# A change to a kernel

A Trainium2 kernel in raw Bass. Each change is traced through the code before it is run; then its result is given, and at the end why.

## The inputs

From the reference program:

~~~python
kernel_name = 'mk_vit_tower_cls_d1_tok_img768_r4_34ed23'
~~~

The reference program's inputs, by name, type and shape:

~~~text
x: float32 [16, 128, 128, 3]
cls_tok: float32 [1, 1, 192]
L0_tok_W: float32 [768, 192]
L0_tok_b: float32 [192]
L0_attn_Wq: float32 [12, 192, 16]
L0_attn_Wk: float32 [12, 192, 16]
L0_attn_Wv: float32 [12, 192, 16]
L0_attn_bq: float32 [12, 16]
L0_attn_bk: float32 [12, 16]
L0_attn_bv: float32 [12, 16]
L0_attn_Wo: float32 [192, 192]
L0_attn_bo: float32 [192]
L0_ffn_slot_params: float32 [192, 8, 4]
L0_ffn_scale: float32 []
L0_ffn_W_down: float32 [8, 192, 24]
L0_ffn_b_down: float32 [8, 24]
L0_ffn_W_up: float32 [8, 24, 192]
L0_ffn_b_up: float32 [8, 192]
~~~

## The kernel

This version passes the check below. Parts that the changes do not touch are left out, as marked.

~~~python
from contextlib import ExitStack
import concourse.bass as bass
from concourse import mybir
F32 = mybir.dt.float32
BF16 = mybir.dt.bfloat16
ALU = mybir.AluOpType
ACT = mybir.ActivationFunctionType
AX = mybir.AxisListType
B, NPATCH, D, PIX = 16, 64, 192, 768
HEADS, HD = 12, 16
TOK = NPATCH + 1
EXPERTS, SLOTS, HID = 8, 4, 24
NS = EXPERTS * SLOTS
PAIRS = B // 2
KC = 2
DC = D // KC
PC = PIX // 128
# ... lines 18 to 23 left out
GROUPS = B // 4
EARLY_IMAGES = B - 4
# ... lines 26 to 29 left out
MASKED = -1e30
# ... lines 31 to 41 left out
def vit_tower_kernel(nc, xt, wtok, pack_a, pack_b, pack_c, out_tok, out_cls):
    with ExitStack() as ctx:
        def sb(name, shape, dt=F32):
            return ctx.enter_context(nc.sbuf_tensor(name, shape, dt))
        def sem(name):
            return ctx.enter_context(nc.semaphore(name))
        ident = sb("ident", [128, 128])
        ident_b = sb("ident_b", [128, 128], BF16)
        causal = sb("causal", [128, HC, TOK], BF16)
        slot_mask = sb("slot_mask", [64, 129], BF16)
        head_mask = sb("head_mask", [DC, HC])
        cls_head_mask = sb("cls_head_mask", [HEADS, HP, VW])
        cls_row_mask = sb("cls_row_mask", [128, GROUPS, B])
        powers = sb("powers", [128, 3])
        halves = sb("halves", [DC, KC, SLOTS])
        wt = sb("wt", [128, PC, D])
        pa = sb("pa", [128, width(FIELDS_A)])
        pb = sb("pb", [DC, width(FIELDS_B)])
# ... lines 60 to 65 left out
        cls_in, b_tok, b_o, b_v = field("cls"), field("btok"), field("bo"), field("bv")
# ... lines 67 to 76 left out
        slot_ss = sb("slot_ss", [DC, KC, SLOTS])
# ... lines 78 to 81 left out
        h_tok = sb("h_tok", [128, D])
# ... lines 83 to 86 left out
        ln1_t = sb("ln1_t", [DC, KC, 2, TOK])
# ... lines 88 to 98 left out
        ctx_n = sb("ctx_n", [128, D])
        ctx_t = sb("ctx_t", [DC, KC, 128])
        ln2_bn = sb("ln2_bn", [128, 6])
# ... lines 102 to 107 stand in the diff
        c_sum = sb("c_sum", [128, 1])
        c_inv = sb("c_inv", [128, 1])
        comb = sb("comb", [128, 2, 2, NS])
# ... lines 111 to 114 left out
        disp = sb("disp", [64, 129])
        disp_t = sb("disp_t", [128, 64])
        disp_cls = sb("disp_cls", [64, 64])
        h_all = sb("h_all", [128, PAIRS, D])
        comb_t = sb("comb_t", [128, PAIRS, 128])
# ... lines 120 to 124 left out
        c_rstd = sb("c_rstd", [64, 2])
        cls_ln = sb("cls_ln", [64, D])
        cls_ln_t = sb("cls_ln_t", [DC, KC, 64])
        cls_v = sb("cls_v", [64, D])
        cls_v_heads = sb("cls_v_heads", [HEADS, HP, VW])
        cls_v_t = sb("cls_v_t", [DC, KC, 64])
# ... lines 131 to 133 left out
        c2_s = sb("c2_s", [64, 7])
        cls_xn = sb("cls_xn", [64, D])
        cls_xn_t = sb("cls_xn_t", [DC, KC, 64])
# ... lines 137 to 145 left out
        bank = [ctx.enter_context(nc.psum_tensor(f"bank{i}", [128, 512], F32)) for i in (4, 5, 6, 7)]
        s_ps = ctx.enter_context(nc.psum_tensor("s_ps", [128, KC, 512], F32))
        pt_ps = ctx.enter_context(nc.psum_tensor("pt_ps", [128, 2, 512], F32))
# ... lines 149 to 158 stand in the diff
        idle_ready, cls_values, cls_bo, cls_xn_col, slot_inv_ready = (sem(n) for n in (
            "idle_ready", "cls_values", "cls_bo", "cls_xn_col", "slot_inv_ready"))
        (tok_done, ln1t_done, qk_done, v_done, s_done, pta_done, ptb_done, pv_done, ot_done, wo_done, xnt_done,
         ll_done, dc_done, xx_done) = (sem(n) for n in (
             "tok_done", "ln1t_done", "qk_done", "v_done", "s_done", "pta_done", "ptb_done", "pv_done", "ot_done",
             "wo_done", "xnt_done", "ll_done", "dc_done", "xx_done"))
        (h_ready, hbo_ready, ln1_step, ln1t_ready, q_ready, k_ready, km_act_ready, km_dve_ready, v_ready, smax_ready, ssub_ready,
         probs_ready, pta_ready, ptb_ready, pinv_ready, ctx_ready, ctxt_ready, h1_ready, ln2_step, xnt_ready,
         cmax_ready, cexp_ready, cinv_ready, comb_ready, dmax_ready, dexp_ready, dinv_ready, disp_ready,
         dcls_ready, dispt_ready, combt_ready, slots_ready) = (sem(n) for n in (
# ... lines 169 to 174 left out
        passed = sem("passed")
        hid_done, hid_ready, ys_done, ys_ready, y_done, y_ready, yc_done, yc_ready, out_sp, out_act = (sem(n) for n in (
            "hid_done", "hid_ready", "ys_done", "ys_ready", "y_done", "y_ready", "yc_done", "yc_ready",
# ... lines 178 to 184 stand in the diff
                 + [f"norm2_{i}" for i in range(1, LN2_STEPS)]
                 + "xn xn_turned xn_t logits max exp inv comb comb_turned comb_t".split())
        CLS = {name: i + 1 for i, name in enumerate(names)}
        def has(eng, s, n):
            if not isinstance(n, int) or n > 0:
                eng.wait_ge(s, n)
        def settled(eng):
            eng.sem_inc(passed, 1)
        def capped(n):
            return min(n, PAIRS) if isinstance(n, int) else n
        def all_slots(eng, run):
# ... lines 196 to 202 stand in the diff
        PC_PARTS = [slice(0, PC // 2), slice(PC // 2, PC)]
        block = ctx.enter_context(nc.Block())
        @block.sync
        def _(sp):
            for i, part in enumerate(PC_PARTS):
                sp.dma_start(wt[:, part, :], wtok[:, part, :]).then_inc(in_wt[i], 16)
            sp.dma_start(xt_next[:, :, :], xt[1]).then_inc(in_next, 16)
            sp.dma_start(pb[:, :], pack_b).then_inc(in_b, 16)
# ... lines 211 to 214 left out
            for first, end in ((0, 3), (3, PAIRS - 2), (PAIRS - 1, PAIRS)):
                sp.wait_ge(y_ready, end)
                sp.dma_start(out_tok[:, first:end, :], h_all[:, first:end, :]).then_inc(out_sp, 16)
# ... lines 218 to 221 left out
        def _(pool):
            made = [0]
            def then(instruction):
                made[0] += 1
                instruction.then_inc(const_a, 1)
                pool.wait_ge(const_a, made[0])
            def keep(tile, compare, fill, base, pattern, channel):
                then(pool.affine_select(out=tile, in_=tile, compare_op=compare, fill=fill, base=base,
                                        pattern=pattern, channel_multiplier=channel))
# ... lines 231 to 239 left out
            then(pool.memset(causal[:, :, :], 0.0))
            for b in range(2):
                keep(causal[64 * b:64 * b + 64], ALU.is_ge, MASKED, 1, [[0, HC], [-1, TOK]], 1)
            then(pool.memset(cls_head_mask[:, :, :], 1.0))
# ... lines 244 to 288 stand in the diff
            def two_transposes(dst, src, rows):
                for kc in range(KC):
                    last = tr(dst[0:DC, kc * rows:(kc + 1) * rows], src[0:rows, kc * DC:(kc + 1) * DC],
                              ident[0:rows, 0:rows])
                return last
# ... lines 294 to 297 left out
            def keep_clock(n, bank):
                for _ in range(n):
                    mm(bank[:, 0:2 * 128], idle[:, 0:128], idle[:, :], start=True, stop=True)
            def cls_part(result):
                if result == "ln_turned":
                    pe.wait_ge(cls_step, CLS["ln"])
                    two_transposes(cls_ps, cls_ln, 64).then_inc(cls_step, 1)
                if result == "v_ps":
                    pe.wait_ge(in_b, 16)
                    pe.wait_ge(cls_step, CLS["ln_t"])
                    two_chunks(cls_ps[0:64, 0:D], lambda k: cls_ln_t[:, k, :], lambda k: w_v[:, k, :])\
                        .then_inc(cls_step, 1)
                if result == "v_turned":
                    pe.wait_ge(cls_step, CLS["v_heads"])
                    two_transposes(cls_ps, cls_v, 64).then_inc(cls_step, 1)
                if result == "wo_ps":
                    pe.wait_ge(in_c, 16)
                    pe.wait_ge(cls_step, CLS["v_t"])
                    two_chunks(cls_ps[0:64, 0:D], lambda k: cls_v_t[:, k, :], lambda k: w_o[:, k, :])\
                        .then_inc(cls_step, 1)
                if result == "xn_turned":
                    pe.wait_ge(cls_step, CLS["xn"])
                    pe.wait_ge(q_ready, 2)
                    two_transposes(qx_ps, cls_xn, 64).then_inc(cls_step, 1)
# ... lines 322 to 324 left out
                if result == "comb_turned":
                    pe.wait_ge(cls_step, CLS["comb"])
                    tr(cls_end_ps[:, 0:64], cc[:, :, :].rearrange("p b s -> p (b s)"), ident[0:64, 0:64])\
                        .then_inc(cls_step, 1)
            def queries_and_keys(p):
# ... lines 330 to 333 left out
                for m in range(KC):
                    q_rhs = lambda k: ln1_t[:, k, :, 1:TOK]
                    k_rhs = lambda k: ln1_t[:, k, :, :]
                    two_chunks(qx_ps[0:DC, m * 128:(m + 1) * 128], lambda k: w_q[:, k, m * DC:(m + 1) * DC], q_rhs)
# ... lines 338 to 349 stand in the diff
                    for i, part in enumerate(PC_PARTS):
# ... lines 351 to 357 stand in the diff
                two_chunks(vm_ps[0:64, 0:D], lambda k: ln1_t[:, k, 0, 1:TOK], lambda k: w_v[:, k, :])
                two_chunks(vm_ps[64:128, 0:D], lambda k: ln1_t[:, k, 1, 1:TOK], lambda k: w_v[:, k, :])\
                    .then_inc(v_done, 1)
            def scores(p, m, early):
                if m == 0:
                    if early and p == 0:
                        pe.wait_ge(const_a, CAUSAL)
                    pe.wait_ge(q_ready, p + 1)
# ... lines 366 to 376 left out
            def turn_probs(p):
# ... lines 378 to 387 left out
            def context(p, early):
# ... lines 389 to 396 left out
                for i in range(HP):
                    for b in range(2):
                        last = mm(o_ps[64 * b:64 * b + 64, i * VW:(i + 1) * VW],
                                  probs_t[:, i, 64 * b:64 * b + 64], v_pairs[:, b, i, :],
                                  start=False, stop=True, skip_group_check=True)
# ... lines 402 to 408 stand in the diff
            def turn_norm1(p):
                pe.wait_ge(ln1_step, LN1_STEPS * (p + 1))
                has(pe, ctx_ready, p - 1)
                two_transposes(o_ps, ln1, 128).then_inc(ln1t_done, 1)
            def projection(p):
# ... lines 414 to 423 stand in the diff
                if early and p == 0:
                    pe.wait_ge(cls_xn_col, 1)
                    pe.wait_ge(const_a, SLOT_MASK)
                    pe.wait_ge(slot_step, SLOT_STEPS)
                two_chunks(kl_ps[:, 0:NS], lambda k: xn_t[:, k, 0:128], lambda k: slot_dirs[:, k, 0, :])
                mm(kl_ps[0:64, 64:64 + 129], ident_b[0:64, 0:64], slot_mask[:, :], start=True, stop=False)
                two_chunks(kl_ps[0:64, 64:64 + 129],
                           lambda k: slot_dirs[:, k, :, :].rearrange("p b s -> p (b s)"),
                           lambda k: xn_t[:, k, :], first=False).then_inc(ll_done, 1)
            def turn_weights(p):
                pe.wait_ge(disp_ready, p + 1)
                pe.wait_ge(comb_ready, p + 1)
# ... lines 436 to 447 stand in the diff
                last.then_inc(xx_done, 1)
            def slot(t, there):
                early = isinstance(t, int)
                if early and t == 1:
# ... lines 452 to 508 stand in the diff
                    at = g * 64 + images.start * SLOTS
                    last = two_chunks(hid_ps[32 * j:32 * j + 32, at:at + len(images) * SLOTS],
                                      lambda k: w_down[:, k, n, :],
                                      lambda k: slots_t[:, k, images.start:images.stop, n * SLOTS:(n + 1) * SLOTS])
                last.then_inc(hid_done, 1)
            def slot_outputs(c):
                for g in range(NG):
                    if c == GROUPS - 1:
                        pe.wait_ge(hid_ready, EXPERTS + 4 * (g + 1))
                    last = mm(ys_bank[c][:, 0:D],
                              hidden[:, g, 4 * c:4 * c + 4, :, :].rearrange("p b e s -> p (b e s)"),
                              w_up[:, g, :], start=g == 0, stop=g == NG - 1)
                last.then_inc(ys_done, 1)
            def token_outputs(p):
# ... lines 523 to 528 left out
                mm(y_bank[p % 3][:, 0:D], comb_t[half, p, :], y_slots[half, p // 2, :], start=True, stop=True)\
                    .then_inc(y_done, 1)
            def cls_outputs(c):
                pe.wait_ge(ys_ready, c + 1)
# ... lines 533 to 572 stand in the diff
            slot_outputs(GROUPS - 1)
            keep_clock(WAIT_BIAS, qx_ps)
# ... lines 575 to 578 left out
        def _(dve):
            dve.memset(table[:, :], 0.0)
            dve.memset(idle[:, :], 0.0).then_inc(idle_ready, 1)
            dve.memset(v_pairs[:, :, :, :], 0.0).then_inc(slot_step, 1)
            dve.memset(comb[:, :, :, :], 0.0).then_inc(slot_step, 1)
            dve.memset(hidden[:, :, :, :, :], 0.0).then_inc(hidden_zero, 1)
# ... lines 585 to 597 stand in the diff
            def cls_value():
                dve.wait_ge(cls_step, CLS["v_ps"])
                dve.tensor_tensor(cls_v[:, :], cls_ps[0:64, 0:D], b_v[0:64], ALU.add).then_inc(cls_step, 1)
                dve.wait_ge(cls_step, CLS["v"])
                dve.tensor_copy(cls_v_heads[:, :, 0:2 * HD], cls_v[0:HEADS].rearrange("h (p w) -> h p w", p=HP))\
                   .then_inc(cls_step, 1)
                dve.wait_ge(cls_step, CLS["v_heads"])
                dve.wait_ge(const_a, CLS_HEADS)
# ... lines 606 to 609 left out
            def norm2_variance(bn, mv, s, src, step, base):
# ... lines 611 to 617 left out
                dve.tensor_scalar(s[:, 1:2], mv[:, 1:2], float(D), None, ALU.mult).then_inc(step, 1)
            def norm2_scaled(mv, s, src, dst, step, base):
                dve.wait_ge(step, base + 4)
                dve.tensor_scalar(s[:, 4:5], s[:, 2:3], L2_EPS, s[:, 3:4], ALU.mult, ALU.add).then_inc(step, 1)
                dve.wait_ge(step, base + 5)
                dve.reciprocal(s[:, 5:6], s[:, 4:5]).then_inc(step, 1)
                dve.wait_ge(step, base + 6)
                dve.tensor_scalar(dst, src, mv[:, 0:1], s[:, 5:6], ALU.subtract, ALU.mult).then_inc(step, 1)
            def cls_output():
                dve.wait_ge(cls_step, CLS["wo_ps"])
                dve.tensor_tensor(cls_h[:, :], cls_ps[0:64, 0:D], b_o[0:64], ALU.add).then_inc(cls_bo, 1)
                dve.wait_ge(cls_bo, 1)
                dve.tensor_tensor(cls_h[:, :], cls_h[:, :], cls_in[0:64], ALU.add).then_inc(cls_step, 1)
                dve.wait_ge(cls_step, CLS["h"])
                norm2_variance(c2_bn, c2_mv, c2_s, cls_h[:, :], cls_step, CLS["h"])
            def cls_norm2():
                norm2_scaled(c2_mv, c2_s, cls_h[:, :], cls_xn[:, :], cls_step, CLS["h"])
# ... lines 635 to 650 left out
            def slot_directions():
# ... lines 652 to 654 left out
                dve.tensor_reduce(slot_ss[:, :, :], slot_sq[:, :, :].rearrange("d k (n s) -> d k s n", s=SLOTS),
                                  AX.X, ALU.add).then_inc(slot_step, 1)
                dve.wait_ge(slot_step, 7)
                dve.tensor_scalar(slot_ss[:, :, :], slot_ss[:, :, :], L2_EPS, None, ALU.add).then_inc(slot_step, 1)
                dve.wait_ge(slot_step, 8)
                dve.reciprocal(slot_inv[:, :, :], slot_ss[:, :, :]).then_inc(slot_step, 1)
                dve.wait_ge(slot_step, 9)
# ... lines 662 to 670 left out
                last.then_inc(slot_step, 1)
            def largest_scores(p):
# ... lines 673 to 676 left out
                for m in range(KC):
                    dve.wait_ge(smax_ready, KC * p + m + 1)
                    has(dve, probs_ready, KC * (p - 1) + m + 1)
                    dve.tensor_tensor(
# ... lines 681 to 694 stand in the diff
                if early and p == 0:
                    dve.wait_ge(const_a, HEAD_MASK)
                for h in range(ACT_HEADS, HC):
                    last = dve.tensor_scalar(k_heads[:, :, :, h, :],
# ... lines 699 to 709 stand in the diff
                settled(dve)
                dve.bn_aggr(ln1_mv[:, :], ln1_bn[:, :]).then_inc(ln1_step, 1)
                dve.wait_ge(ln1_step, LN1_STEPS * p + 2)
                dve.tensor_scalar(ln1_rstd[:, 0:1], ln1_mv[:, 1:2], LN_EPS, None, ALU.add).then_inc(ln1_step, 1)
            def norm1(p):
                dve.wait_ge(ln1_step, LN1_STEPS * p + 4)
                has(dve, ln1t_done, p)
                dve.tensor_scalar(ln1[:, :], h_tok[:, :], ln1_mv[:, 0:1], ln1_rstd[:, 1:2],
                                  ALU.subtract, ALU.mult).then_inc(ln1_step, 1)
            def largest_logits(p):
                dve.wait_ge(ll_done, p + 1)
                has(dve, cexp_ready, p)
                has(dve, dexp_ready, p)
                dve.tensor_reduce(c_max[:, :], kl_ps[:, 0:NS], AX.X, ALU.max, negate=True).then_inc(cmax_ready, 1)
                dve.tensor_reduce(d_max[:, :], kl_ps[0:64, 64:64 + 129], AX.X, ALU.max, negate=True)\
                   .then_inc(dmax_ready, 1)
            def normalise_context(p):
# ... lines 727 to 732 left out
                dve.tensor_tensor(
# ... lines 734 to 736 left out
                    ALU.mult).then_inc(ctx_ready, 1)
            def routing_weights(p):
# ... lines 739 to 751 left out
                dve.tensor_scalar(disp[:, :], d_exp[:, :], d_inv[:, 0:1], None, ALU.mult).then_inc(disp_ready, 1)
            def spread_values(p):
                dve.wait_ge(v_done, p + 1)
                has(dve, pv_done, p)
                for b in range(2):
                    rows = slice(64 * b, 64 * b + 64)
                    for e in range(2):
                        head = lambda x: x[rows].rearrange("p (i e d) -> p e i d", e=2, d=HD)[:, e]
                        last = dve.tensor_tensor(v_pairs[64 * e:64 * e + 64, b, :, HD * e:HD * e + HD],
                                                 head(vm_ps[:, 0:D]), head(b_v), ALU.add)
# ... lines 762 to 821 stand in the diff
                token_residual(p)
            dve.wait_ge(yc_done, 1)
            dve.tensor_tensor(cls_out[:, :], yc_ps[0:B, 0:D], cls_h[0:B, :], ALU.add).then_inc(yc_ready, 1)
        @block.scalar
        def _(act):
            for i, part in enumerate(PC_PARTS):
                act.dma_start(xt_first[:, part, :], xt[0, :, part, :]).then_inc(in_first[i], 16)
            act.dma_start(pa[:, :], pack_a).then_inc(in_a, 16)
            def load_table(function):
                act.wait_ge(idle_ready, 1)
                act.activation(table[:, :], table[:, :], function)
            def halves_of(ps, n):
                return ps[0:DC, 0:2 * n].rearrange("p (k r) -> p k r", k=KC)
            def exponentials(p):
# ... lines 836 to 843 left out
            def queries(p):
                act.wait_ge(qk_done, p + 1)
                has(act, s_done, KC * p)
                for m in range(KC):
                    last = act.activation(q_t[:, m, :], qx_ps[0:DC, m * 128:(m + 1) * 128], ACT.Identity,
                                          bias=b_q[0:DC, m:m + 1])
                last.then_inc(q_ready, 1)
            def keys(p):
                has(act, km_dve_ready, p)
                for m in range(KC):
                    last = act.activation(k_t[:, m, :], kl_ps[0:DC, m * 2 * TOK:(m + 1) * 2 * TOK], ACT.Identity,
                                          bias=b_k[0:DC, m:m + 1])
                last.then_inc(k_ready, 1)
            def spread_keys(p, early):
# ... lines 858 to 865 left out
            def turned_norm2(p):
                act.wait_ge(xnt_done, p + 1)
                has(act, ll_done, p)
                act.activation(xn_t[:, :, 0:128], halves_of(qx_ps, 128), ACT.Copy).then_inc(xnt_ready, 1)
            def turned_probs(p):
                act.wait_ge(pta_done, p + 1)
                has(act, pv_done, p)
                turned = pt_ps[:, :, 0:HPC * 128].rearrange("p m (i q) -> p m i q", i=HPC)
                act.activation(probs_t[:, 0:HPC, :], turned[:, 0], ACT.Copy).then_inc(pta_ready, 1)
                act.wait_ge(ptb_done, p + 1)
                act.activation(probs_cls_t[:, :], pt_ps[0:HEADS, 1, HPC * 128:(HPC + 1) * 128], ACT.Copy)
                act.activation(probs_t[:, HPC:HP, :], turned[:, 1], ACT.Copy).then_inc(ptb_ready, 1)
            def routing(p):
# ... lines 879 to 886 left out
            def turned_weights(p):
                act.wait_ge(dc_done, p + 1)
                has(act, xx_done, p)
                act.activation(disp_t[:, :], qx_ps[:, 0:64], ACT.Copy).then_inc(dispt_ready, 1)
                act.activation(comb_t[:, p, :], qx_ps[:, 128:256], ACT.Copy).then_inc(combt_ready, 1)
            def turned_context(p, bank):
                act.wait_ge(ot_done, p + 1)
                has(act, wo_done, p)
                act.activation(ctx_t[:, :, :], halves_of(bank, 128), ACT.Copy).then_inc(ctxt_ready, 1)
            def turned_norm1(p):
                act.wait_ge(ln1t_done, p + 1)
                has(act, v_done, p)
                for k in range(KC):
                    last = act.activation(ln1_t[:, k, :, 1:TOK],
                                          o_ps[0:DC, k * 128:(k + 1) * 128].rearrange("p (b r) -> p b r", b=2),
                                          ACT.Copy)
                last.then_inc(ln1t_ready, 1)
            def slot_inputs(p):
                act.wait_ge(xx_done, p + 1)
# ... lines 906 to 945 stand in the diff
                    rows = slice(32 * j, 32 * j + 32)
                    at = g * 64 + images.start * SLOTS
# ... lines 948 to 953 stand in the diff
            turned_norm2(PAIRS - 2)
# ... lines 955 to 967 stand in the diff
            load_table(ACT.Gelu)
            turned_weights(PAIRS - 1)
            slot_inputs(PAIRS - 1)
# ... lines 971 to 973 left out
            act.dma_start(out_tok[:, PAIRS - 2, :], h_all[:, PAIRS - 2, :]).then_inc(out_act, 16)
# ... lines 975 to 983 left out
def kernel(**inputs):
# ... lines 985 to 991 left out
    wt = a["tok_W"].reshape(PC, 128, D).transpose(1, 0, 2)
# ... lines 993 to 1027 left out
~~~

## The check

Each version is built for the chip and then run in the instruction-level simulator with its race detector on. The run must end, and the outputs must be finite and agree with the reference within bounds. A version can fail by a data race, a semaphore race, a deadlock, NaN or inf, wrong values, a read of memory that it has not written, or a refusal by the build. The simulator fills memory that was never written with NaN and refuses most reads of bytes that still belong to an earlier tile.

## Change 1, to the kernel above

~~~diff
--- before.py
+++ after.py
@@ -102,6 +102,7 @@
         ln2_mv = sb("ln2_mv", [128, 2])
         ln2_s = sb("ln2_s", [128, 7])
         xn = sb("xn", [128, D])
+        xn_last = sb("xn_last", [128, D])
         xn_t = sb("xn_t", [DC, KC, 129])
         c_max = sb("c_max", [128, 1])
         c_exp = sb("c_exp", [128, NS])
@@ -149,10 +150,12 @@
         qx_ps, kl_ps, vm_ps, o_ps = bank
         cls_ps = pt_ps[:, 0, :]
         cls_end_ps = s_ps[:, 1, :]
+        tok_first_ps, tok_second_ps = vm_ps, s_ps[:, 0, :]
         hid_ps = s_ps[:, 0, :]
         ys_bank = [s_ps[:, 1, :], pt_ps[:, 0, :], pt_ps[:, 1, :], vm_ps]
         y_bank = [o_ps, pt_ps[:, 0, :], pt_ps[:, 1, :]]
         yc_ps = s_ps[:, 1, :]
+        last_context_ps = pt_ps[:, 0, :]
         in_next, in_a, in_b, in_c = (sem(n) for n in ("in_next", "in_a", "in_b", "in_c"))
         in_first, in_wt = [sem("in_first_0"), sem("in_first_1")], [sem("in_wt_0"), sem("in_wt_1")]
         const_a, hidden_zero, slot_step, cls_step = (sem(n) for n in ("const_a", "hidden_zero", "slot_step", "cls_step"))
@@ -178,7 +181,7 @@
             "out_sp", "out_act"))
         SLOT_STEPS = 10
         WAIT_INPUTS, WAIT_EMBEDDING, WAIT_NORM1, WAIT_KEYS, WAIT_NORM2, WAIT_SOFTMAX, WAIT_GELU, WAIT_BIAS = (
-            12, 6, 0, 12, 13, 6, 12, 6)
+            12, 0, 8, 0, 13, 0, 12, 6)
         IDENT, POWERS, HEAD_MASK, CAUSAL, CLS_HEADS, SLOT_MASK, CONSTANTS = 2, 5, 8, 12, 15, 18, 23
         LN1_STEPS, LN2_STEPS = 5, 7
         names = ("stats mean var_eps rstd ln ln_turned ln_t v_ps v v_heads v_turned v_t wo_ps h".split()
@@ -196,7 +199,7 @@
             def peeled(first, end):
                 for t in range(first, end):
                     run(t, lambda k: 0 <= t + k < PAIRS)
-            peeled(-2, 2)
+            peeled(1, 2)
             with eng.Fori(2, PAIRS - 2) as t:
                 run(t, lambda k: True)
             peeled(PAIRS - 2, PAIRS - 1)
@@ -244,45 +247,52 @@
             keep(cls_head_mask[:, :, 0:2 * HD].rearrange("h p (e d) -> h p e d", e=2), ALU.is_equal, 0.0, 0,
                  [[-2, HP], [-1, 2], [0, HD]], 1)
             keep(cls_head_mask[:, :, 2 * HD:VW], ALU.is_equal, 0.0, 0, [[-2, HP], [-1, 2]], 1)
-            then(pool.memset(slot_mask[:, :], 0.0))
-            for b in range(2):
-                then(pool.memset(slot_mask[NS * b:NS * b + NS, 64 * (1 - b):64 * (1 - b) + 64], MASKED))
-            then(pool.memset(cls_row_mask[:, :, :], 1.0))
-            for b in range(4):
-                keep(cls_row_mask[NS * b:NS * b + NS], ALU.is_equal, 0.0, -b, [[-4, GROUPS], [1, B]], 0)
-            assert made[0] == CONSTANTS
+            def late_masks():
+                then(pool.memset(slot_mask[:, :], 0.0))
+                for b in range(2):
+                    then(pool.memset(slot_mask[NS * b:NS * b + NS, 64 * (1 - b):64 * (1 - b) + 64], MASKED))
+                then(pool.memset(cls_row_mask[:, :, :], 1.0))
+                for b in range(4):
+                    keep(cls_row_mask[NS * b:NS * b + NS], ALU.is_equal, 0.0, -b, [[-4, GROUPS], [1, B]], 0)
+                assert made[0] == CONSTANTS
             def power(dst, src, exponents, step, n):
                 pool.wait_ge(step, n)
                 pool.tensor_tensor(dst, src, exponents, ALU.pow).then_inc(step, 1)
-            def norm1(p):
+            def norm1_power(p):
                 power(ln1_rstd[:, 1:2], ln1_rstd[:, 0:1], powers[:, 0:1], ln1_step, LN1_STEPS * p + 3)
+            def residual(p):
                 pool.wait_ge(h_ready, p + 1)
                 pool.tensor_tensor(h_all[:, p, :], h_tok[:, :], b_o, ALU.add).then_inc(hbo_ready, 1)
+            def norm2_powers(p):
+                power(ln2_s[:, 2:4], ln2_s[:, 0:2], powers[:, 1:3], ln2_step, LN2_STEPS * p + 3)
+            def cls_share(p):
+                pool.wait_ge(disp_ready, p + 1)
+                has(pool, xx_done, p)
+                settled(pool)
+                pool.tensor_scalar(disp_cls[:, :], ident[0:64, 0:64], disp[:, 128:129], None,
+                                   ALU.mult).then_inc(dcls_ready, 1)
             def slot(t, there):
-                early = isinstance(t, int)
-                if early and t == -2:
-                    pool.wait_ge(in_a, 16)
-                    power(c_rstd[:, 1:2], c_rstd[:, 0:1], powers[0:64, 0:1], cls_step, CLS["var_eps"])
-                if early and t == 0:
-                    power(c2_s[:, 2:4], c2_s[:, 0:2], powers[0:64, 1:3], cls_step, CLS["norm2_3"])
-                if there(-1):
-                    power(ln2_s[:, 2:4], ln2_s[:, 0:2], powers[:, 1:3], ln2_step, LN2_STEPS * (t - 1) + 3)
-                if there(2) and not (early and t == -1):
-                    norm1(t + 2)
-                if early and t == -2:
-                    norm1(1)
-                if early and t == -1:
-                    power(slot_ss[:, :, :], slot_ss[:, :, :], halves[:, :, :], slot_step, 6)
-                if there(-1):
-                    p = t - 1
-                    pool.wait_ge(disp_ready, p + 1)
-                    has(pool, xx_done, p)
-                    settled(pool)
-                    pool.tensor_scalar(disp_cls[:, :], ident[0:64, 0:64], disp[:, 128:129], None,
-                                       ALU.mult).then_inc(dcls_ready, 1)
+                norm2_powers(t - 1)
+                if there(2):
+                    norm1_power(t + 2)
+                    residual(t + 2)
+                cls_share(t - 1)
+            pool.wait_ge(in_a, 16)
+            norm1_power(0)
+            power(c_rstd[:, 1:2], c_rstd[:, 0:1], powers[0:64, 0:1], cls_step, CLS["var_eps"])
+            residual(0)
+            norm1_power(1)
+            residual(1)
+            late_masks()
+            power(slot_ss[:, :, :], slot_ss[:, :, :], halves[:, :, :], slot_step, 6)
+            power(c2_s[:, 2:4], c2_s[:, 0:2], powers[0:64, 1:3], cls_step, CLS["norm2_3"])
+            norm1_power(2)
+            residual(2)
             all_slots(pool, slot)
-            slot(PAIRS - 1, lambda k: k <= 0)
-            slot(PAIRS, lambda k: k < 0)
+            norm2_powers(PAIRS - 2)
+            norm2_powers(PAIRS - 1)
+            cls_share(PAIRS - 2)
+            cls_share(PAIRS - 1)
         @block.tensor
         def _(pe):
             mm, tr = pe.matmul, pe.transpose
@@ -338,12 +348,10 @@
                     last = two_chunks(kl_ps[0:DC, m * 2 * TOK:(m + 1) * 2 * TOK],
                                       lambda k: w_k[:, k, m * DC:(m + 1) * DC], k_rhs)
                 last.then_inc(qk_done, 1)
-            def embedding(p, first=False):
+            def embedding(p, bank, first=False):
                 if not first:
                     pe.wait_ge(in_next, 16 * p)
                 has(pe, slots_ready, p - 3)
-                if isinstance(p, int):
-                    has(pe, h_ready, p)
                 has(pe, v_ready, p - 1)
                 x = xt_first if first else xt_next
                 for c in range(PC):
@@ -351,7 +359,7 @@
                         if first and c == part.start:
                             pe.wait_ge(in_wt[i], 16)
                             pe.wait_ge(in_first[i], 16)
-                    last = mm(vm_ps[:, 0:D], x[:, c, :], wt[:, c, :], start=c == 0, stop=c == PC - 1)
+                    last = mm(bank[:, 0:D], x[:, c, :], wt[:, c, :], start=c == 0, stop=c == PC - 1)
                 last.then_inc(tok_done, 1)
             def values(p):
                 has(pe, h_ready, capped(p + 2))
@@ -402,7 +410,7 @@
                 last.then_inc(pv_done, 1)
             def turn_context(p, bank):
                 pe.wait_ge(ctx_ready, p + 1)
-                if bank is kl_ps:
+                if bank is not last_context_ps:
                     has(pe, cexp_ready, p)
                     has(pe, dexp_ready, p)
                 two_transposes(bank, ctx_n, 128).then_inc(ot_done, 1)
@@ -414,10 +422,10 @@
                 pe.wait_ge(ctxt_ready, p + 1)
                 has(pe, ln1t_ready, capped(p + 3))
                 two_chunks(o_ps[:, 0:D], lambda k: ctx_t[:, k, :], lambda k: w_o[:, k, :]).then_inc(wo_done, 1)
-            def turn_norm2(p):
+            def turn_norm2(p, tokens):
                 pe.wait_ge(ln2_step, LN2_STEPS * (p + 1))
                 has(pe, q_ready, capped(p + 3))
-                two_transposes(qx_ps, xn, 128).then_inc(xnt_done, 1)
+                two_transposes(qx_ps, tokens, 128).then_inc(xnt_done, 1)
             def logits(p, early):
                 pe.wait_ge(xnt_ready, p + 1)
                 has(pe, k_ready, capped(p + 3))
@@ -436,12 +444,12 @@
                 settled(pe)
                 tr(qx_ps[:, 128:256], comb[:, :, :, :].rearrange("p c b s -> p (c b s)"), ident[:, :])
                 tr(qx_ps[:, 0:64], disp[:, 0:128], ident[0:64, 0:64]).then_inc(dc_done, 1)
-            def slot_inputs(p):
+            def slot_inputs(p, tokens):
                 pe.wait_ge(dispt_ready, p + 1)
                 pe.wait_ge(dcls_ready, p + 1)
                 has(pe, v_ready, capped(p + 3))
                 for kc in range(KC):
-                    mm(vm_ps[0:DC, kc * 64:(kc + 1) * 64], xn[:, kc * DC:(kc + 1) * DC], disp_t[:, :],
+                    mm(vm_ps[0:DC, kc * 64:(kc + 1) * 64], tokens[:, kc * DC:(kc + 1) * DC], disp_t[:, :],
                        start=True, stop=False)
                     last = mm(vm_ps[0:DC, kc * 64:(kc + 1) * 64], cls_xn[:, kc * DC:(kc + 1) * DC],
                               disp_cls[:, :], start=False, stop=True)
@@ -452,57 +460,25 @@
                     pe.wait_ge(cls_xn_col, 1)
                 if there(1):
                     queries_and_keys(t + 1)
-                if early and t == -2:
-                    pe.wait_ge(idle_ready, 1)
-                    keep_clock(WAIT_INPUTS, vm_ps)
-                if early and t == 0:
-                    pe.wait_ge(cls_bo, 1)
-                    turn_probs(0)
-                if there(2) and not (early and t == -1):
-                    embedding(t + 2, early and t == -2)
-                if early and t == -2:
-                    pe.wait_ge(const_a, IDENT)
-                    cls_part("ln_turned")
-                    keep_clock(WAIT_EMBEDDING, o_ps)
-                    embedding(1)
-                    cls_part("v_ps")
-                    keep_clock(WAIT_NORM1, o_ps)
-                if early and t == -1:
-                    values(0)
-                    cls_part("v_turned")
-                    keep_clock(WAIT_KEYS, o_ps)
-                    cls_part("wo_ps")
-                if early and t == PAIRS - 2:
+                if there(2):
+                    embedding(t + 2, vm_ps)
+                else:
                     pe.wait_ge(slots_ready, PAIRS - 3)
                     pe.wait_ge(v_ready, PAIRS - 1)
                     keep_clock(WAIT_NORM2, vm_ps)
-                if there(-1):
-                    turn_norm2(t - 1)
-                if there(0):
-                    if not (early and t == 0):
-                        turn_probs(t)
-                if there(-1):
-                    logits(t - 1, early)
-                if there(0):
-                    context(t, early)
-                if there(1):
-                    if not (early and t == -1):
-                        values(t + 1)
-                    scores(t + 1, 0, early)
-                if early and t == 0:
-                    cls_part("xn_turned")
-                if there(-1):
-                    turn_weights(t - 1)
-                if there(0):
-                    turn_context(t, kl_ps)
-                if there(1):
-                    scores(t + 1, 1, early)
+                turn_norm2(t - 1, xn)
+                turn_probs(t)
+                logits(t - 1, early)
+                context(t, early)
+                values(t + 1)
+                scores(t + 1, 0, early)
+                turn_weights(t - 1)
+                turn_context(t, kl_ps)
+                scores(t + 1, 1, early)
                 if there(2):
                     turn_norm1(t + 2)
-                if there(-1):
-                    slot_inputs(t - 1)
-                if there(0):
-                    projection(t)
+                slot_inputs(t - 1, xn)
+                projection(t)
             def hidden_units(images):
                 for n in range(EXPERTS):
                     g, j = divmod(n, 4)
@@ -533,40 +509,70 @@
                 last = mm(yc_ps[0:B, 0:D], cls_comb_t[:, c, :], y_slots[:, c, :], start=c == 0, stop=c == GROUPS - 1)
                 if c == GROUPS - 1:
                     last.then_inc(yc_done, 1)
+            pe.wait_ge(idle_ready, 1)
+            keep_clock(WAIT_INPUTS, vm_ps)
+            embedding(0, tok_first_ps, True)
+            embedding(1, tok_second_ps)
+            pe.wait_ge(const_a, IDENT)
+            turn_norm1(0)
+            cls_part("ln_turned")
+            keep_clock(WAIT_NORM1, qx_ps)
+            pe.wait_ge(cls_step, CLS["ln_t"])
+            queries_and_keys(0)
+            cls_part("v_ps")
+            values(0)
+            turn_norm1(1)
+            cls_part("v_turned")
+            pe.wait_ge(q_ready, 1)
+            pe.wait_ge(k_ready, 1)
+            queries_and_keys(1)
+            scores(0, 0, True)
+            scores(0, 1, True)
+            cls_part("wo_ps")
+            embedding(2, vm_ps)
+            pe.wait_ge(cls_bo, 1)
+            turn_probs(0)
+            context(0, True)
+            values(1)
+            scores(1, 0, True)
+            cls_part("xn_turned")
+            turn_context(0, kl_ps)
+            scores(1, 1, True)
+            turn_norm1(2)
+            projection(0)
             all_slots(pe, slot)
             pe.wait_ge(ssub_ready, KC * PAIRS)
             pe.wait_ge(slots_ready, EARLY_IMAGES // 2)
             hidden_units(range(0, EARLY_IMAGES))
             cls_part("logits")
             turn_probs(PAIRS - 1)
-            turn_norm2(PAIRS - 2)
             pe.wait_ge(v_ready, PAIRS)
             keep_clock(WAIT_SOFTMAX, vm_ps)
             context(PAIRS - 1, True)
+            turn_norm2(PAIRS - 2, xn)
+            turn_context(PAIRS - 1, last_context_ps)
             logits(PAIRS - 2, True)
-            pe.wait_ge(xnt_ready, PAIRS - 1)
-            turn_context(PAIRS - 1, qx_ps)
-            keep_clock(WAIT_SOFTMAX // 2, vm_ps)
             projection(PAIRS - 1)
             turn_weights(PAIRS - 2)
             cls_part("comb_turned")
-            slot_inputs(PAIRS - 2)
+            pe.wait_ge(cls_step, CLS["comb_t"])
             pe.wait_ge(hid_ready, EXPERTS)
-            pe.wait_ge(cls_step, CLS["comb_t"])
-            for c in range(GROUPS - 1):
-                slot_outputs(c)
+            slot_outputs(0)
+            slot_outputs(1)
+            slot_inputs(PAIRS - 2, xn)
             pe.wait_ge(combt_ready, PAIRS - 1)
-            turn_norm2(PAIRS - 1)
-            for p in range(2):
+            turn_norm2(PAIRS - 1, xn_last)
+            slot_outputs(2)
+            logits(PAIRS - 1, True)
+            for p in range(3):
                 token_outputs(p)
-            logits(PAIRS - 1, True)
-            for p in range(2, EARLY_IMAGES // 2):
+            cls_outputs(0)
+            turn_weights(PAIRS - 1)
+            for p in range(3, EARLY_IMAGES // 2):
                 token_outputs(p)
-            turn_weights(PAIRS - 1)
-            for c in range(GROUPS - 1):
-                cls_outputs(c)
-            slot_inputs(PAIRS - 1)
-            keep_clock(WAIT_BIAS, o_ps)
+            slot_inputs(PAIRS - 1, xn_last)
+            cls_outputs(1)
+            cls_outputs(2)
             pe.wait_ge(slots_ready, PAIRS)
             hidden_units(range(EARLY_IMAGES, B))
             keep_clock(WAIT_GELU, qx_ps)
@@ -585,13 +591,13 @@
             dve.wait_ge(slot_step, 2)
             dve.memset(v_pairs[0:64, :, :, 2 * HD:2 * HD + 1], 1.0).then_inc(slot_step, 1)
             dve.memset(v_pairs[64:128, :, :, 2 * HD + 1:VW], 1.0).then_inc(slot_step, 1)
-            def cls_norm():
-                dve.wait_ge(in_a, 16)
+            def cls_statistics():
                 dve.bn_stats(c_bn[:, :], cls_in[0:64]).then_inc(cls_step, 1)
                 dve.wait_ge(cls_step, CLS["stats"])
                 dve.bn_aggr(c_mv[:, :], c_bn[:, :]).then_inc(cls_step, 1)
                 dve.wait_ge(cls_step, CLS["mean"])
                 dve.tensor_scalar(c_rstd[:, 0:1], c_mv[:, 1:2], LN_EPS, None, ALU.add).then_inc(cls_step, 1)
+            def cls_norm():
                 dve.wait_ge(cls_step, CLS["rstd"])
                 dve.tensor_scalar(cls_ln[:, :], cls_in[0:64], c_mv[:, 0:1], c_rstd[:, 1:2], ALU.subtract, ALU.mult)\
                    .then_inc(cls_step, 1)
@@ -681,14 +687,16 @@
                         s_sub[:, m * HC:(m + 1) * HC, :], src[:, m],
                         s_max[:, m * HC:(m + 1) * HC].unsqueeze(2).to_broadcast([128, HC, TOK]), ALU.subtract)\
                        .then_inc(ssub_ready, 1)
-            def residual_and_norm2(p):
+            def residual_and_variance(p):
                 dve.wait_ge(wo_done, p + 1)
                 dve.wait_ge(hbo_ready, p + 1)
                 dve.tensor_tensor(h_all[:, p, :], o_ps[:, 0:D], h_all[:, p, :], ALU.add).then_inc(h1_ready, 1)
                 dve.wait_ge(h1_ready, p + 1)
                 norm2_variance(ln2_bn, ln2_mv, ln2_s, h_all[:, p, :], ln2_step, LN2_STEPS * p)
-                has(dve, xx_done, p)
-                norm2_scaled(ln2_mv, ln2_s, h_all[:, p, :], xn[:, :], ln2_step, LN2_STEPS * p)
+            def norm2(p, tokens):
+                if tokens is xn:
+                    has(dve, xx_done, p)
+                norm2_scaled(ln2_mv, ln2_s, h_all[:, p, :], tokens[:, :], ln2_step, LN2_STEPS * p)
             def spread_keys(p, early):
                 dve.wait_ge(k_ready, p + 1)
                 has(dve, s_done, KC * p)
@@ -699,11 +707,11 @@
                                              k_t[:, :, :].rearrange("d m (b j) -> d m b j", j=TOK),
                                              head_mask[:, h:h + 1], None, ALU.mult)
                 last.then_inc(km_dve_ready, 1)
-            def norm1_statistics(p):
+            def norm1_statistics(p, bank):
                 dve.wait_ge(tok_done, p + 1)
                 has(dve, hbo_ready, p)
                 has(dve, ln1_step, LN1_STEPS * p)
-                dve.tensor_tensor(h_tok[:, :], vm_ps[:, 0:D], b_tok, ALU.add).then_inc(h_ready, 1)
+                dve.tensor_tensor(h_tok[:, :], bank[:, 0:D], b_tok, ALU.add).then_inc(h_ready, 1)
                 dve.wait_ge(h_ready, p + 1)
                 dve.bn_stats(ln1_bn[:, :], h_tok[:, :]).then_inc(ln1_step, 1)
                 dve.wait_ge(ln1_step, LN1_STEPS * p + 1)
@@ -762,60 +770,61 @@
                 last.then_inc(v_ready, 1)
             def slot(t, there):
                 early = isinstance(t, int)
-                if early and t == -2:
-                    cls_norm()
-                if there(0):
-                    largest_scores(t)
-                if there(-1):
-                    residual_and_norm2(t - 1)
-                if early and t == 0:
-                    cls_output()
-                if there(1):
-                    spread_keys(t + 1, early)
-                if there(2) and not (early and t == -1):
-                    norm1_statistics(t + 2)
-                if early and t == 0:
-                    cls_norm2()
-                if there(-1):
-                    largest_logits(t - 1)
+                largest_scores(t)
+                residual_and_variance(t - 1)
+                norm2(t - 1, xn)
+                spread_keys(t + 1, early)
+                if there(2):
+                    norm1_statistics(t + 2, vm_ps)
+                largest_logits(t - 1)
                 if there(2):
                     norm1(t + 2)
-                if early and t == -2:
-                    norm1_statistics(1)
-                    cls_value()
-                if there(-1):
-                    routing_weights(t - 1)
-                if there(0):
-                    normalise_context(t)
-                if there(1):
-                    spread_values(t + 1)
-                if early and t == -1:
-                    slot_directions()
+                routing_weights(t - 1)
+                normalise_context(t)
+                spread_values(t + 1)
             def slot_biases(c):
                 dve.wait_ge(ys_done, c + 1)
                 dve.tensor_tensor(y_slots[:, c, :], ys_bank[c][:, 0:D], b_up, ALU.add).then_inc(ys_ready, 1)
             def token_residual(p):
                 dve.wait_ge(y_done, p + 1)
                 dve.tensor_tensor(h_all[:, p, :], y_bank[p % 3][:, 0:D], h_all[:, p, :], ALU.add).then_inc(y_ready, 1)
+            dve.wait_ge(in_a, 16)
+            norm1_statistics(0, tok_first_ps)
+            cls_statistics()
+            norm1(0)
+            cls_norm()
+            norm1_statistics(1, tok_second_ps)
+            cls_value()
+            norm1(1)
+            spread_keys(0, True)
+            spread_values(0)
+            slot_directions()
+            largest_scores(0)
+            cls_output()
+            spread_keys(1, True)
+            norm1_statistics(2, vm_ps)
+            cls_norm2()
+            norm1(2)
+            normalise_context(0)
+            spread_values(1)
             all_slots(dve, slot)
             largest_scores(PAIRS - 1)
-            residual_and_norm2(PAIRS - 2)
+            residual_and_variance(PAIRS - 2)
+            norm2(PAIRS - 2, xn)
             cls_largest_logit()
             normalise_context(PAIRS - 1)
             largest_logits(PAIRS - 2)
             cls_weights()
+            residual_and_variance(PAIRS - 1)
             routing_weights(PAIRS - 2)
+            norm2(PAIRS - 1, xn_last)
             cls_rows()
-            residual_and_norm2(PAIRS - 1)
-            for c in range(GROUPS - 1):
-                slot_biases(c)
-            for p in range(2):
-                token_residual(p)
+            slot_biases(0)
+            slot_biases(1)
             largest_logits(PAIRS - 1)
-            for p in range(2, 4):
-                token_residual(p)
+            slot_biases(2)
             routing_weights(PAIRS - 1)
-            for p in range(4, EARLY_IMAGES // 2):
+            for p in range(EARLY_IMAGES // 2):
                 token_residual(p)
             slot_biases(GROUPS - 1)
             for p in range(EARLY_IMAGES // 2, PAIRS):
@@ -906,40 +915,18 @@
                 act.activation(slots_t[:, :, bass.ds(2 * p, 2), :].rearrange("d k b s -> d k (b s)"),
                                halves_of(vm_ps, 64), ACT.Copy).then_inc(slots_ready, 1)
             def slot(t, there):
-                early = isinstance(t, int)
-                if early and t == -2:
-                    act.wait_ge(cls_step, CLS["ln_turned"])
-                    act.activation(ln1_t[:, :, :, 0], halves_of(cls_ps, 64)[:, :, 0:2], ACT.Copy)
-                    act.activation(cls_ln_t[:, :, :], halves_of(cls_ps, 64), ACT.Copy).then_inc(cls_step, 1)
-                if there(0):
-                    exponentials(t)
-                if there(1):
-                    queries(t + 1)
-                    keys(t + 1)
-                    if early and t == 0:
-                        turned_probs(0)
-                    spread_keys(t + 1, early)
-                if early and t == -1:
-                    act.wait_ge(cls_step, CLS["v_turned"])
-                    act.activation(cls_v_t[:, :, :], halves_of(cls_ps, 64), ACT.Copy).then_inc(cls_step, 1)
-                if there(-1):
-                    turned_norm2(t - 1)
-                if there(0) and not (early and t == 0):
-                    turned_probs(t)
-                if there(-1):
-                    routing(t - 1)
-                    turned_weights(t - 1)
-                if early and t == 0:
-                    act.wait_ge(cls_step, CLS["xn_turned"])
-                    act.activation(cls_xn_t[:, :, :], halves_of(qx_ps, 64), ACT.Copy).then_inc(cls_step, 1)
-                    act.activation(xn_t[:, :, 128:129], halves_of(qx_ps, 64)[:, :, 0:1], ACT.Copy)\
-                       .then_inc(cls_xn_col, 1)
-                if there(0):
-                    turned_context(t, kl_ps)
+                exponentials(t)
+                queries(t + 1)
+                keys(t + 1)
+                spread_keys(t + 1, False)
+                turned_norm2(t - 1)
+                turned_probs(t)
+                routing(t - 1)
+                turned_weights(t - 1)
+                turned_context(t, kl_ps)
                 if there(2):
                     turned_norm1(t + 2)
-                if there(-1):
-                    slot_inputs(t - 1)
+                slot_inputs(t - 1)
             def hidden_units(images):
                 for n in range(EXPERTS):
                     g, j = divmod(n, 4)
@@ -948,6 +935,26 @@
                     act.activation(hidden[rows, g, images.start:images.stop, n, :],
                                    hid_ps[rows, at:at + len(images) * SLOTS].rearrange("p (b s) -> p b s", s=SLOTS),
                                    ACT.Gelu, bias=b_down[rows, g:g + 1]).then_inc(hid_ready, 1)
+            turned_norm1(0)
+            act.wait_ge(cls_step, CLS["ln_turned"])
+            act.activation(ln1_t[:, :, :, 0], halves_of(cls_ps, 64)[:, :, 0:2], ACT.Copy)
+            act.activation(cls_ln_t[:, :, :], halves_of(cls_ps, 64), ACT.Copy).then_inc(cls_step, 1)
+            queries(0)
+            keys(0)
+            turned_norm1(1)
+            spread_keys(0, True)
+            act.wait_ge(cls_step, CLS["v_turned"])
+            act.activation(cls_v_t[:, :, :], halves_of(cls_ps, 64), ACT.Copy).then_inc(cls_step, 1)
+            queries(1)
+            keys(1)
+            exponentials(0)
+            turned_probs(0)
+            spread_keys(1, True)
+            act.wait_ge(cls_step, CLS["xn_turned"])
+            act.activation(cls_xn_t[:, :, :], halves_of(qx_ps, 64), ACT.Copy).then_inc(cls_step, 1)
+            act.activation(xn_t[:, :, 128:129], halves_of(qx_ps, 64)[:, :, 0:1], ACT.Copy).then_inc(cls_xn_col, 1)
+            turned_context(0, kl_ps)
+            turned_norm1(2)
             all_slots(act, slot)
             exponentials(PAIRS - 1)
             turned_probs(PAIRS - 1)
@@ -955,13 +962,13 @@
             act.wait_ge(cls_step, CLS["max"])
             act.activation(cc_exp[:, :], cls_end_ps[0:64, 0:NS], ACT.Exp, bias=cc_max[:, 0:1],
                            accum_out=cc_sum[:, 0:1]).then_inc(cls_step, 1)
+            turned_context(PAIRS - 1, last_context_ps)
+            routing(PAIRS - 2)
             act.wait_ge(hid_done, 1)
             act.wait_ge(hidden_zero, 1)
             hidden_units(range(0, EARLY_IMAGES))
-            turned_context(PAIRS - 1, qx_ps)
+            turned_weights(PAIRS - 2)
             load_table(ACT.Exp)
-            routing(PAIRS - 2)
-            turned_weights(PAIRS - 2)
             slot_inputs(PAIRS - 2)
             turned_norm2(PAIRS - 1)
             routing(PAIRS - 1)
~~~

### Trace

1. Hunks in order.
- SBUF gains `xn_last` [128,192] F32, 768 B per partition.
- Aliases: `tok_first_ps` = vm_ps, `tok_second_ps` = s_ps bank 0, `last_context_ps` = pt_ps bank 0.
- The `WAIT_*` counts change. `peeled(-2, 2)` becomes `peeled(1, 2)`.
- Pool: the last masks move to `late_masks`, powers and residuals are split, and prologue and tail are written out.
- PE: `embedding` takes a bank and loses `has(pe, h_ready, p)`; `turn_norm2` and `slot_inputs` take `tokens`; prologue and tail are straight code.
- DVE: statistics, residual/variance and norm2 are split, with a new prologue and tail order.
- ACT: new prologue; in the tail turned_context(7) and routing(6) precede the first Gelu group.

2. Semaphore numbers. From `names`: ln=5, ln_t=7, v_ps=8, v_heads=10, v_turned=11, v_t=12, wo_ps=13, h=14, norm2_3=17, xn=21. ln1_step runs 5 per pair and ln2_step 7 per pair. PAIRS=8, so slots run t=1, 2..5, 6.

3. Do the embeddings lose a needed h_ready wait? Embedding 0 goes to vm_ps and embedding 1 to s_ps bank 0. `values(0)` rewrites vm_ps after h_ready>=2. scores(0) rewrites s_ps bank 0 later on PE, behind that same wait, so DVE has read both banks. embedding(2) waits v_ready>=1, and values(0) had h_ready 2. embedding(3) follows values(1), which waits h_ready 3. No read is left uncovered.

4. First norms. DVE raises ln1_step to 3, Pool's `norm1_power(0)` makes 4, and norm1(0) makes 5. cls_statistics reaches 3, Pool makes rstd 4, and cls_norm makes 5. Pool takes residual(0) on h_ready 1, giving hbo_ready 1, which norm1_statistics(1) needs before overwriting h_tok. norm1_power(1) waits 8, reached by those statistics. No cycle.

5. o_ps and ln1_t. turn_norm1(1) rewrites o_ps after ACT has read it if ln1t_ready 1 was waited for. The start of `queries_and_keys` is left out. The unchanged call must wait for its ln1_t rows, since ACT writes them, and the new `CLS["ln_t"]` wait also follows turned_norm1(0) on ACT's FIFO queue; its copy is last of three there. ACT turned_norm1(1) waits v_done 1, after values(0) has read ln1_t. The cls column is covered by the added ln_t wait.

6. Weights in pb. queries_and_keys(0) now precedes `cls_part("v_ps")`, which has `pe.wait_ge(in_b, 16)`. Is w_q or w_k in pb with no other wait? The field lists and the head of queries_and_keys are left out, so neither the location nor a local wait can be read. This is the largest uncertainty: printed lines neither close it nor prove a race.

7. Rest of the prologue. PE waits q_ready 1 and k_ready 1 before rewriting qx_ps and kl_ps. ACT queries(1) waits s_done 2; PE issues both scores(0) halves without needing queries(1). Those scores need both spread_keys(0), which ACT and DVE place earlier. v_turned needs DVE's cls_value, which needs CLS_HEADS=15, made before late_masks. wo_ps waits v_t=12, already queued on ACT before queries(1). DVE reaches cls_output after largest_scores(0), and turn_probs(0) waits cls_bo, so pt_ps bank 0 is free. This chain moves.

8. Pool's middle. late_masks runs 16..23 after residual(1). Then slot_ss waits 6 from slot_directions, and c2_s waits 17 from cls_output. Once past slot_directions, DVE reaches norm1_statistics(2) without more Pool work, since hbo_ready is 2; tok_done 3 comes from embedding(2). cls_norm2 needs 18 and norm1(2) needs ln1_step 14, served in that order. values(1) waits h_ready 3. logits(0) at t=1 still waits SLOT_MASK and SLOT_STEPS.

9. Slots. t=1: Pool does norm2_powers(0), norm1_power(3), residual(3), cls_share(0), matching DVE's residual_and_variance(0), norm2(0), norm1_statistics(3), routing_weights(0). t=4 is the same with pairs 3 and 6. t=6 drops there(2) and takes keep_clock after slots_ready 5 and v_ready 7. The removed conditions around the calls that each trip still makes were all true there.

10. Tail to projection(7). context(7) waits for the turned probabilities (part of its waits is left out, but it reads probs_t), so pt_ps bank 0 may receive turn_context(7). That waits ctx_ready 8, and DVE normalises before largest_logits(6). ACT has turned_norm2(6), cls exp, turned_context(7), routing(6); PE supplies them in turn. DVE variance(7) waits wo_done 8, and projection(7) precedes turn_weights(6). Pool's norm2_powers(7) precedes cls_share(6), while DVE gives variance(7) before routing_weights(6). No loop.

11. `xn_last`. Who writes it before turn_norm2(7)? norm2(7, xn_last) ends ln2_step at 56, which PE waits for. xn remains whole for slot_inputs(6), which now comes later. qx_ps is free because of combt_ready 7. logits(7) rewrites kl_ps after comb_ready 7 and disp_ready 7 were waited for in turn_weights(6).

12. Slot output banks. slot_outputs(0) uses s_ps bank 1 after comb_t; slot_outputs(1) uses pt_ps bank 0 after projection(7) waited ctxt_ready 8; slot_outputs(2) uses pt_ps bank 1. DVE biases 0 and 1, then largest_logits(7), then bias 2. PE issues logits(7) before any token output, so even a ys_ready 3 wait is satisfiable. The waits in token_outputs are left out. Before the change token_outputs(2) also wrote pt_ps bank 1 after bias 2, with no printed wait ordering them; the function is unchanged. Its exact value is not shown.

13. Last pair. turn_weights(7) waits routing_weights(7), which DVE issues before token residuals; token_outputs(0..2), ahead of it on PE, go to the three banks of `y_bank` and need no residual; token 3 follows with residuals free to run. vm_ps for slot_inputs(7): ACT read it before turned_norm2(7), and PE waited xnt_ready 8. cls_outputs accumulate in s_ps bank 1, a different bank from the interleaved groups, so `first_mm` of the others, which the Trainium skill on PSUM says clears a whole bank, does not touch it. hidden_units(12..15) uses bank 0.

14. Legality. The new operands are PSUM for PE, DVE and ACT only; Pool touches SBUF only. Space grows by 768 B; the total cannot be formed.

15. Weighing. No printed line gives a cycle or an unordered overlap. The riskiest new access is the earlier w_q/w_k read, whose wait is unseen; a race would be the failure if it is missing. The riskiest bank reuse, s_ps bank 0 for embedding 1, is closed by `has(pe, h_ready, capped(p + 2))`. The forecast is a pass, with real doubt.

Verdict before the run: it passes the check (chance of passing: 66 in 100).

### Result

The version failed with a data race.

~~~text
RaceCondition: Single-core race (core 0)
READ(pb) without proper synchronization with prior op WRITE(pb) that updates in_b to 16, but this READ only waited on in_b >= 0. The prior op is SDMA packets on HWDGE queue of SP (qSPDynamicHW) engines 0,1,2,3,4,5,6,7,8,9,10,11,12,13,14,15 (#3 on engine 0).
Prior Instruction I-55 :  SP DMACopy out=[dt.float32@pb_set:[[1152, 96], [1, 1152]]] in=[dt.float32@pack_b_set:[[1152, 96], [1, 1152]]] queue=qSPDynamicHW mode=Copy oob_is_err=True cce_op=AluOpType.bypass single_packet=False ant_dge_precooked=True  update:S[in_b]+=16
Current Instruction I-265 :  PE Matmult wait:S[ln1t_ready]>=1 out=[dt.float32@bank4_set:[[512, 96], [1, 128]]] in=[dt.float32@ln1_t_set+1:[[260, 96], [65, 2], [1, 64]], dt.float32@pb_set:[[1152, 96], [1, 96]]] start_tensor_calc=True stop_tensor_calc=False tile_size=(128, 128) tile_position=(0, 0) 
~~~

## Trying a fix

Step 6 names this fault: I-55's load of `pb` raises `in_b` to 16, while PE's I-265, writing `bank4` (`qx_ps`) with a wait of `ln1t_ready` >= 1, read `pb` in `queries_and_keys(0)`, ahead of `cls_part("v_ps")`. PE needs the `in_b` wait before that call.

~~~diff
--- before.py
+++ after.py
@@ -519,4 +519,5 @@
             keep_clock(WAIT_NORM1, qx_ps)
             pe.wait_ge(cls_step, CLS["ln_t"])
+            pe.wait_ge(in_b, 16)
             queries_and_keys(0)
             cls_part("v_ps")
~~~

The full count of 16 now precedes PE's first printed-order use of `w_q` and `w_k`; the ACT reads follow `qk_done`. SP raises `in_b` independently, so the wait adds no cycle, count or space. The run stopped in the prologue, so a second fault in the reordered tail may remain, chiefly `token_outputs(2)` writing `pt_ps` bank 1 near `slot_biases(2)`, whose ordering wait is left out. A pass is more likely than not. Chance of passing: 75 in 100.

The patched version passed the check.

The run confirms that the wait before `queries_and_keys(0)` is enough for this check; the patched version was not run on a chip. It cures the fault, since PE now waits for the load itself, and it gives up no part of the change. The later `pe.wait_ge(in_b, 16)` in `"v_ps"` is now redundant; the head of `queries_and_keys` would also do. In which pack the ACT bias reads lie rests on left-out field lists. The feared fault near `token_outputs(2)` did not show.

## Why change 1 failed

The deciding rule comes from the Trainium skill on DMA: only the full 16 means all data landed. In the passing kernel `cls_part("v_ps")` ran at t=-2, so its wait covered later weight reads on the in-order PE stream. `embedding(1)` waits for `in_next`, which proves nothing about `pb`. A chip could multiply by weights not yet landed, since the earlier work does not order the load before the read (not run).

The trace in hindsight. Step 6 reached the exact place, "queries_and_keys(0) now precedes `cls_part("v_ps")`", and then left the question open; step 15 forecast a pass.

In effect a second wait was assumed inside `queries_and_keys`. No printed line supports it, and the printed shapes fit weights that lie in `pb`. `w_q` is contracted with `ln1_t`, which has DC = 96 partitions, and `pb` is declared `[DC, ...]`, while `pa` has 128. The old order needed just one wait, in the first reader, and that reader had moved behind. None of the other waits printed ahead of the call (`idle_ready`, `in_wt`, `in_first`, `in_next`, `const_a`, `ln1_step`, `cls_step`) stands for `in_b`, and none of the printed prologue steps that feed them waits for `in_b`.

Step 5 also miscounts slightly: `turned_norm1(0)` issues KC = 2 activations, so the `cls_ln_t` copy is the fourth activation, not the third. Its conclusion stands. The semaphore numbers in steps 2, 4 and 8 recount correctly.

To carry over. When a loop's first trips are rewritten as straight code and calls change order, find for each input DMA semaphore the first reader on each engine in the new order, and check that a wait for the full count still stands before it, on that engine or on another whose later signal it waits for. A wait held inside one helper protects later helpers only while that helper runs first.
